# A change to a kernel

A Trainium2 kernel in raw Bass. Each change is traced through the code before it is run; then its result is given, and at the end why.

## The kernel

This version passes the check below.

~~~python
from contextlib import ExitStack
import concourse.bass as bass
from concourse import mybir
F32 = mybir.dt.float32
F32R = mybir.dt.float32r
I32 = mybir.dt.int32
ALU = mybir.AluOpType
ACT = mybir.ActivationFunctionType
AX = mybir.AxisListType
B, F, D = 512, 39, 16
M = 128
BB = 32
NBLK = B // BB
COLS = BB * D
TILES = 4
TB = BB // TILES
SHIFTS = (F + 1) // 2
SPT = 3
L0T = -(-SHIFTS // SPT)
ROWS = SPT * F
FPC = 4
CH = -(-F // FPC)
GF = 4
NG = -(-F // GF)
FX = F + 1
PATTERN = ["adaadadaad", "adaadadaad", "adaadadaad", "adaadadaad"]
DIRECT = 2
D_RING, A_RING, P_RING = 2, 3, 4
D_OFF = [sum(p.count("d") for p in PATTERN[:t]) for t in range(TILES + 1)]
A_OFF = [sum(p.count("a") for p in PATTERN[:t]) for t in range(TILES + 1)]
ND, NA = D_OFF[TILES], A_OFF[TILES]
assert ND % D_RING == 0 and NA % A_RING == 0
P_OFF = [A_OFF[t] - DIRECT * t for t in range(TILES + 1)]
NP = P_OFF[TILES]
assert NP % P_RING == 0
ADD_OFF = [P_OFF[t] - t for t in range(TILES + 1)]
NADD = ADD_OFF[TILES]
EARLY_Z0 = 2
Z0_AT = {(0, 1): [2], (0, 2): [3], (0, 3): [4], (1, 1): [5], (1, 2): [6]}
L0_AT = {(0, 6): 0, (0, 8): 1, (1, 0): 2, (1, 2): 3, (1, 4): 4, (1, 6): 5, (1, 8): 6}
Z0_AT_FIRST = {(0, 2): [0], (0, 3): [1], (1, 0): [2], (1, 1): [3, 4], (1, 2): [5], (1, 3): [6]}
L0_AT_FIRST = {(1, 1): 0, (1, 2): 1, (1, 4): 2, (1, 6): 3, (1, 7): 4, (1, 9): 5, (2, 2): 6}
WARMING = 3
FIRST_PIECES = [(0, 1), (1, 3), (3, 5), (5, L0T)]
GATHERS_AT = [0, 4, 3, 3]
GATHERS_AT_FIRST = [0, 0, 5, 5]
LAST = BB * (F - FPC * (CH - 1))
assert BB * FPC == 128 and SHIFTS % FPC == 0
SCR_DMAS, LOAD_DMAS = 3, 4
W2_EARLY = 28
W2_CHUNK, W2_RING = 7, 3
W2_CHUNKS = [(f, min(f + W2_CHUNK, F)) for f in range(0, F, W2_CHUNK)]
W2_AHEAD = 3
L2_RING = 4
assert W2_EARLY % W2_CHUNK == 0 and W2_RING * W2_CHUNK * M + L2_RING * B <= F * M
def on_pool(f):
    return f % 4 == 3
def turn(f, pool):
    return sum(on_pool(i) == pool for i in range(f + 1))
def adds_before_free(p):
    t = max(t for t in range(TILES) if P_OFF[t] <= p)
    return ADD_OFF[t] + max(p - P_OFF[t], 1)
def starts(b):
    return isinstance(b, int) and b == 0
def build(nc, tables, ids, w0a, w0b, w1, w2, wt1, bt1, wt2, bt2, wt3, dense, mask, ident, out):
    scratch = nc.dram_tensor("x0_rows", (F + SHIFTS, BB, D), F32, kind="Internal").ap()
    scr_rows = scratch.rearrange("f b d -> f (b d)")
    H1T, H2T = wt1.shape[1] // 128, wt2.shape[1] // 128
    with ExitStack() as ctx:
        def sb(name, shape, dt=F32):
            return ctx.enter_context(nc.sbuf_tensor(name, shape, dt))
        def sem(name):
            return ctx.enter_context(nc.semaphore(name))
        w1h = sb("w1h", [128, F * M], F32R)
        w1l = sb("w1l", [128, F * M], F32R)
        w0s = sb("w0s", [128, L0T, M])
        w2late = sb("w2late", [128, (F - W2_EARLY) * M])
        wt1_sb = sb("wt1_sb", [128, 4, H1T * 128])
        wt2_sb = sb("wt2_sb", [128, H1T, H2T * 128])
        wt3_sb = sb("wt3_sb", [128, H2T])
        bt1_sb = sb("bt1_sb", [128, H1T])
        bt2_sb = sb("bt2_sb", [128, H2T])
        mask_sb = sb("mask_sb", [128, TB])
        ident_sb = sb("ident_sb", [128, ROWS])
        dense_sb = sb("dense_sb", [16, B])
        ids_sb = sb("ids_sb", [128, (NBLK + 1) * CH], I32)
        base_sb = ids_sb[:, NBLK * CH:(NBLK + 1) * CH]
        idx = sb("idx", [128, CH], I32)
        idx_first = sb("idx_first", [128, 2, CH], I32)
        emb = sb("emb", [128, CH, D])
        emb_first = sb("emb_first", [128, 2, CH, D])
        x0t = sb("x0t", [128, COLS])
        pairs = sb("pairs", [128, L0T, COLS])
        x1f = sb("x1f", [128, COLS])
        x1h = sb("x1h", [128, COLS], F32R)
        x1l = sb("x1l", [128, COLS], F32R)
        x0c = sb("x0c", [128, TILES, FX])
        prods = sb("prods", [128, P_RING, GF * M])
        parts = sb("parts", [128, 2, 2 + DIRECT, GF * M])
        cur1 = sb("cur1", [128, 2, M])
        x0d = sb("x0d", [128, 2, TB, FX])
        gram = sb("gram", [128, FX, B])
        s0 = sb("s0", [128, B])
        s2 = sb("s2", [128, B])
        y_sb = sb("y_sb", [1, B])
        graw = gram[:, :, :].rearrange("p f b -> p (f b)")
        w1raw = graw[:, 0:F * M]
        w0braw = graw[:, F * M:F * M + L0T * M].rearrange("p (t m) -> p t m", m=M)
        w2early = pairs[:, :, :].rearrange("p t n -> p (t n)")
        h1 = prods[:, 0:H1T, :]
        h2 = parts[:, 0, 0:H2T, :]
        def w2_slot(w, i):
            at = M * W2_CHUNK * (i % W2_RING)
            return w[:, at:at + M * (W2_CHUNKS[i][1] - W2_CHUNKS[i][0])]
        def gram_slot(w, f):
            at = M * W2_CHUNK * W2_RING + B * (f % L2_RING)
            return w[:, at:at + B]
        def w2_part(a, b):
            if b <= W2_EARLY:
                return w2early[:, M * a:M * b]
            return w2late[:, M * (a - W2_EARLY):M * (b - W2_EARLY)]
        psd = [ctx.enter_context(nc.psum_tensor(f"psd{i}", [128, 512], F32)) for i in range(D_RING)]
        psa = [ctx.enter_context(nc.psum_tensor(f"psa{i}", [128, 512], F32)) for i in range(A_RING)]
        ps0 = ctx.enter_context(nc.psum_tensor("ps0", [128, 512], F32))
        pst = ctx.enter_context(nc.psum_tensor("pst", [128, 512], F32))
        psg = ctx.enter_context(nc.psum_tensor("psg", [128, 512], F32))
        ids_in, w0_in, w1_in, const_in, mlp_in, w2a_in, w2b_in = (
            sem(n) for n in ("ids_in", "w0_in", "w1_in", "const_in", "mlp_in", "w2a_in", "w2b_in"))
        w0_summed = sem("w0_summed")
        w1h_ready = sem("w1h_ready")
        w1l_ready = sem("w1l_ready")
        ones_ready = sem("ones_ready")
        idx_ready = sem("idx_ready")
        gathered_first = [sem(f"gathered_first{i}") for i in range(2)]
        gathered = sem("gathered")
        scr_written = sem("scr_written")
        loaded = sem("loaded")
        loaded_first = [sem(f"loaded_first{i}") for i in range(len(FIRST_PIECES) - 1)]
        z0_ready = sem("z0_ready")
        l0_done = sem("l0_done")
        tr_done = sem("tr_done")
        x1f_ready = sem("x1f_ready")
        x1h_ready = sem("x1h_ready")
        x1l_ready = sem("x1l_ready")
        x0c_ready = sem("x0c_ready")
        y_d = sem("y_d")
        y_a = sem("y_a")
        acc_steps = sem("acc_steps")
        act_prods = sem("act_prods")
        pool_adds = sem("pool_adds")
        c1_ready = sem("c1_ready")
        x0d_ready = sem("x0d_ready")
        g2_done = sem("g2_done")
        g2_copied = sem("g2_copied")
        w2h_ready = sem("w2h_ready")
        w2l_pool = sem("w2l_pool")
        w2l_dve = sem("w2l_dve")
        gh_ready = sem("gh_ready")
        gl_pool = sem("gl_pool")
        gl_dve = sem("gl_dve")
        l2_steps = sem("l2_steps")
        s2_ready = sem("s2_ready")
        h1_done = sem("h1_done")
        h1_ready = sem("h1_ready")
        h2_done = sem("h2_done")
        h2_ready = sem("h2_ready")
        y_done = sem("y_done")
        y_ready = sem("y_ready")
        stored = sem("stored")
        block = ctx.enter_context(nc.Block())
        @block.sync
        def _(sp):
            def rows_at(row, parts, n):
                return bass.AP(scr_rows.tensor, row * COLS, [[D, parts], [FPC * COLS, n], [1, D]])
            def rows_to_dram(b):
                src = emb
                if starts(b):
                    src = emb_first[:, 0, :, :]
                    sp.wait_ge(gathered_first[0], 16 * CH)
                elif isinstance(b, int) and b == 1:
                    src = emb_first[:, 1, :, :]
                    sp.wait_ge(gathered_first[1], 16 * CH)
                    sp.wait_ge(loaded, 16 * LOAD_DMAS)
                    for done in loaded_first:
                        sp.wait_ge(done, 16 * SPT)
                else:
                    sp.wait_ge(gathered, 16 * CH * (b - 1))
                    sp.wait_ge(loaded, 16 * LOAD_DMAS * b)
                sp.dma_start(rows_at(0, 128, CH - 1), src[:, 0:CH - 1, :]).then_inc(scr_written, 16)
                sp.dma_start(rows_at(FPC * (CH - 1), LAST, 1), src[0:LAST, CH - 1:CH, :]).then_inc(scr_written, 16)
                sp.dma_start(rows_at(F, 128, SHIFTS // FPC), src[:, 0:SHIFTS // FPC, :]).then_inc(scr_written, 16)
            def load_rows(b):
                sp.wait_ge(scr_written, 16 * SCR_DMAS * (b + 1))
                sp.wait_ge(l0_done, b)
                sp.wait_ge(tr_done, b)
                src = bass.AP(scr_rows.tensor, 0, [[0, SPT], [COLS, F], [1, COLS]])
                sp.dma_start(x0t[0:ROWS, :], src).then_inc(loaded, 16)
                for k in range(SPT):
                    n = len(range(k, SHIFTS, SPT))
                    src = bass.AP(scr_rows.tensor, k * COLS, [[COLS, F], [SPT * COLS, n], [1, COLS]])
                    sp.dma_start(pairs[F * k:F * k + F, 0:n, :], src).then_inc(loaded, 16)
            def load_first_rows():
                sp.wait_ge(scr_written, 16 * SCR_DMAS)
                src = bass.AP(scr_rows.tensor, 0, [[0, SPT], [COLS, F], [1, COLS]])
                sp.dma_start(x0t[0:ROWS, :], src).then_inc(loaded, 16)
                for (first, end), done in zip(FIRST_PIECES, [loaded, *loaded_first]):
                    for k in range(SPT):
                        n = min(end, len(range(k, SHIFTS, SPT))) - first
                        src = bass.AP(scr_rows.tensor, (k + SPT * first) * COLS, [[COLS, F], [SPT * COLS, n], [1, COLS]])
                        sp.dma_start(pairs[F * k:F * k + F, first:first + n, :], src).then_inc(done, 16)
            sp.dma_start(ids_sb[:, :], ids).then_inc(ids_in, 16)
            sp.dma_start(w0s[0:ROWS, :, :], w0a).then_inc(w0_in, 16)
            sp.dma_start(w0braw[F:ROWS, 0, :], w0b[F:ROWS, 0, :]).then_inc(w0_in, 16)
            sp.dma_start(w0braw[0:ROWS, 1:L0T, :], w0b[:, 1:L0T, :]).then_inc(w0_in, 16)
            sp.dma_start(w1raw.rearrange("g (f m) -> g f m", m=M), w1.rearrange("(f g) m -> g f m", g=128)).then_inc(w1_in, 16)
            rows_to_dram(0)
            load_first_rows()
            rows_to_dram(1)
            load_rows(1)
            rows_to_dram(2)
            load_rows(2)
            with sp.Fori(1, NBLK - 2) as b:
                rows_to_dram(b + 2)
                load_rows(b + 2)
            w2v = w2.rearrange("(f g) m -> g f m", g=128)
            sp.dma_start(w2late[:, :].rearrange("g (f m) -> g f m", m=M), w2v[:, W2_EARLY:F, :]).then_inc(w2b_in, 16)
            sp.dma_start(wt1_sb[:, 0:3, :], wt1[0:384, :].rearrange("(k p) n -> p k n", p=128)).then_inc(mlp_in, 16)
            sp.dma_start(wt1_sb[0:16, 3, :], wt1[384:400, :]).then_inc(mlp_in, 16)
            sp.dma_start(wt2_sb[:, :, :], wt2.rearrange("(k p) n -> p k n", p=128)).then_inc(mlp_in, 16)
            sp.wait_ge(l0_done, NBLK)
            sp.dma_start(w2early.rearrange("g (f m) -> g f m", m=M), w2v[:, 0:W2_EARLY, :]).then_inc(w2a_in, 16)
            sp.wait_ge(y_ready, 1)
            sp.dma_start(out.rearrange("b o -> o b"), y_sb[:, :]).then_inc(stored, 16)
            sp.wait_ge(stored, 16)
        @block.gpsimd
        def _(pool):
            def row_numbers(b, at):
                pool.wait_ge(scr_written, 16 * SCR_DMAS * b)
                pool.tensor_tensor(idx[:, :], ids_sb[:, at], base_sb, ALU.add).then_inc(idx_ready, 1)
            def gather(c):
                n = BB * min(FPC, F - FPC * c)
                pool.indirect_dma_start(emb[0:n, c, :], None, tables,
                                        bass.IndirectOffsetOnAxis(idx[0:n, c:c + 1], 0)).then_inc(gathered, 16)
            def block_of(b, gather_ahead, at=None):
                c = 0
                gathers = GATHERS_AT_FIRST if starts(b) else GATHERS_AT
                first_tile = min(t for t in range(TILES) if gathers[t])
                for t in range(TILES):
                    T = b * TILES + t
                    n_adds = ADD_OFF[t + 1] - ADD_OFF[t]
                    for k in range(max(n_adds, gathers[t])):
                        if gather_ahead and t == first_tile - 1 and k == n_adds - 1:
                            row_numbers(b + 3, at)
                        if k == 1:
                            pool.wait_ge(x0c_ready, T + 1)
                            if t >= 2 or not starts(b):
                                pool.wait_ge(g2_done, T - 1)
                            pool.tensor_tensor(x0d[:, t % 2, :, :],
                                               x0c[:, t, :].unsqueeze(1).to_broadcast([128, TB, FX]),
                                               mask_sb[:, :].unsqueeze(2).to_broadcast([128, TB, FX]),
                                               ALU.mult).then_inc(x0d_ready, 1)
                        if k < n_adds:
                            p = P_OFF[t] + k + 1
                            if k == 0:
                                if t >= 2 or not starts(b):
                                    pool.wait_ge(c1_ready, T - 1)
                            else:
                                pool.wait_ge(pool_adds, b * NADD + ADD_OFF[t] + k)
                            pool.wait_ge(act_prods, b * NA + A_OFF[t] + k + 2)
                            first = prods[:, (p - 1) % P_RING, :] if k == 0 else parts[:, t % 2, 1, :]
                            if gather_ahead and t == first_tile and k == 0:
                                pool.wait_ge(idx_ready, b + 4)
                            pool.tensor_tensor(parts[:, t % 2, 1, :], first, prods[:, p % P_RING, :],
                                               ALU.add).then_inc(pool_adds, 1)
                        if gather_ahead and k < gathers[t]:
                            gather(c)
                            c += 1
            pool.wait_ge(ids_in, 16)
            for b in range(2):
                pool.tensor_tensor(idx_first[:, b, :], ids_sb[:, b * CH:b * CH + CH], base_sb, ALU.add).then_inc(idx_ready, 1)
                pool.wait_ge(idx_ready, b + 1)
                for c in range(CH):
                    n = BB * min(FPC, F - FPC * c)
                    pool.indirect_dma_start(emb_first[0:n, b, c, :], None, tables,
                                            bass.IndirectOffsetOnAxis(idx_first[0:n, b, c:c + 1], 0)
                                            ).then_inc(gathered_first[b], 16)
            pool.tensor_tensor(idx[:, :], ids_sb[:, 2 * CH:3 * CH], base_sb, ALU.add).then_inc(idx_ready, 1)
            pool.memset(x0c[:, :, F:FX], 1.0).then_inc(ones_ready, 1)
            pool.wait_ge(idx_ready, 3)
            for c in range(CH):
                gather(c)
            pool.wait_ge(ones_ready, 1)
            pool.wait_ge(const_in, 16 * 5)
            block_of(0, True, slice(3 * CH, 4 * CH))
            with pool.Fori(1, NBLK - 3) as b:
                block_of(b, True, bass.ds((b + 3) * CH, CH))
            block_of(NBLK - 3, False)
            block_of(NBLK - 2, False)
            block_of(NBLK - 1, False)
            pool.wait_ge(w2h_ready, 1)
            pool.tensor_tensor(w2_slot(w1l, 0), w2_part(*W2_CHUNKS[0]), w2_slot(w1h, 0).bitcast(F32),
                               ALU.subtract).then_inc(w2l_pool, 1)
            for f in range(F):
                if on_pool(f):
                    pool.wait_ge(gh_ready, f + 1)
                    if f >= L2_RING:
                        pool.wait_ge(l2_steps, f - L2_RING + 1)
                    pool.tensor_tensor(gram_slot(w1l, f), gram[:, f, :], gram_slot(w1h, f).bitcast(F32),
                                       ALU.subtract).then_inc(gl_pool, 1)
        @block.vector
        def _(dve):
            def z0(b, k):
                if k == 0:
                    dve.wait_ge(loaded, 16 * LOAD_DMAS * (b + 1))
                if starts(b):
                    for (first, end), done in zip(FIRST_PIECES[1:], loaded_first):
                        if k == first:
                            dve.wait_ge(done, 16 * SPT)
                rows = F * len(range(SPT * k, min(SPT * k + SPT, SHIFTS)))
                dve.tensor_tensor(pairs[0:rows, k, :], x0t[0:rows, :], pairs[0:rows, k, :], ALU.mult).then_inc(z0_ready, 1)
            def low_part(b, t):
                dve.wait_ge(x1h_ready, b * TILES + t + 1)
                c = slice(128 * t, 128 * t + 128)
                dve.tensor_tensor(x1l[:, c], x1f[:, c], x1h[:, c].bitcast(F32), ALU.subtract).then_inc(x1l_ready, 1)
            def sum_cur0(b, at):
                dve.wait_ge(x1f_ready, b + 1)
                dve.tensor_reduce(s0[:, at], x1f[:, :].rearrange("p (b d) -> p b d", d=D), AX.X, ALU.add)
            def finish_tile(T, t):
                if not isinstance(T, int) or T >= 2:
                    dve.wait_ge(g2_done, T - 1)
                dve.tensor_reduce(cur1[:, t % 2, :],
                                  parts[:, t % 2, :, :].rearrange("p k (j m) -> p m (k j)", m=M),
                                  AX.X, ALU.add).then_inc(c1_ready, 1)
            def block_of(b, ahead, ahead2, at=None):
                for t in range(TILES):
                    T = b * TILES + t
                    groups = [g for g in range(NG) if PATTERN[t][g] == "d"]
                    for n, g in enumerate(groups):
                        d = D_OFF[t] + n
                        y = psd[d % D_RING]
                        G = b * ND + d
                        dve.wait_ge(y_d, G + 1)
                        if n == 0:
                            dve.wait_ge(x0c_ready, T + 1)
                            dve.tensor_tensor(parts[:, t % 2, 0, :].rearrange("p (j m) -> p j m", m=M),
                                              y[:, :].rearrange("p (j m) -> p j m", m=M),
                                              x0c[:, t, GF * g:GF * g + GF].unsqueeze(2).to_broadcast([128, GF, M]),
                                              ALU.mult).then_inc(acc_steps, 2)
                        else:
                            nf = min(GF, F - GF * g)
                            for j in range(nf):
                                if j == 0:
                                    dve.wait_ge(acc_steps, 2 * G - 1)
                                if j == 2:
                                    dve.wait_ge(acc_steps, 2 * G)
                                acc = parts[:, t % 2, 0, M * j:M * j + M]
                                op = dve.scalar_tensor_tensor(acc, y[:, M * j:M * j + M],
                                                              x0c[:, t, GF * g + j:GF * g + j + 1], acc,
                                                              ALU.mult, ALU.add)
                                if j in (1, nf - 1):
                                    op.then_inc(acc_steps, 1)
                        if n == 0:
                            tp = (t - 1) % TILES
                            bp = b if t else b - 1
                            if t or not starts(b):
                                dve.wait_ge(act_prods, bp * NA + A_OFF[tp + 1])
                                dve.wait_ge(pool_adds, bp * NADD + ADD_OFF[tp + 1])
                                dve.wait_ge(acc_steps, 2 * (bp * ND + D_OFF[tp + 1]))
                                finish_tile(T - 1, tp)
                        if t == 1 and n == 3:
                            low_part(b, TILES - 1)
                        z0_at = Z0_AT_FIRST if starts(b) else Z0_AT
                        if ahead:
                            for k in z0_at.get((t, n), []):
                                z0(b + 1, k)
                        if t == 2 and ahead and n == 2:
                            sum_cur0(b + 1, at)
                        if t == 2 and ahead and n == 3:
                            low_part(b + 1, 0)
                            low_part(b + 1, 1)
                        if t == 3 and ahead and n == 1:
                            low_part(b + 1, 2)
                        if ahead2 and t == 3 and 0 < n <= EARLY_Z0:
                            z0(b + 2, n - 1)
            dve.memset(w0braw[0:F, 0, :], 0.0).then_inc(w0_summed, 1)
            dve.wait_ge(w0_summed, 1)
            dve.wait_ge(w0_in, 48)
            dve.tensor_tensor(w0s[0:ROWS, :, :], w0s[0:ROWS, :, :], w0braw[0:ROWS, :, :], ALU.add).then_inc(w0_summed, 1)
            third = F * M // 3
            for k in range(3):
                c = slice(k * third, (k + 1) * third)
                dve.wait_ge(w1h_ready, k + 1)
                dve.tensor_tensor(w1l[:, c], w1raw[:, c], w1h[:, c].bitcast(F32), ALU.subtract).then_inc(w1l_ready, 1)
            for k in range(L0T):
                z0(0, k)
            for t in range(3):
                low_part(0, t)
            sum_cur0(0, slice(0, BB))
            block_of(0, True, True, slice(BB, 2 * BB))
            with dve.Fori(1, NBLK - 2) as b:
                block_of(b, True, True, bass.ds((b + 1) * BB, BB))
            block_of(NBLK - 2, True, False, slice((NBLK - 1) * BB, NBLK * BB))
            block_of(NBLK - 1, False, False)
            dve.wait_ge(act_prods, NBLK * NA)
            dve.wait_ge(pool_adds, NBLK * NADD)
            dve.wait_ge(acc_steps, 2 * NBLK * ND)
            finish_tile(NBLK * TILES - 1, TILES - 1)
            for f in range(F):
                for i in range(1, len(W2_CHUNKS)):
                    if f == (W2_CHUNKS[i - 1][0] - W2_AHEAD if i > 1 else 0):
                        dve.wait_ge(w2h_ready, i + 1)
                        if i >= W2_RING:
                            dve.wait_ge(l2_steps, W2_CHUNKS[i - W2_RING][1])
                        dve.tensor_tensor(w2_slot(w1l, i), w2_part(*W2_CHUNKS[i]), w2_slot(w1h, i).bitcast(F32),
                                          ALU.subtract).then_inc(w2l_dve, 1)
                if not on_pool(f):
                    dve.wait_ge(gh_ready, f + 1)
                    if f >= L2_RING:
                        dve.wait_ge(l2_steps, f - L2_RING + 1)
                    dve.tensor_tensor(gram_slot(w1l, f), gram[:, f, :], gram_slot(w1h, f).bitcast(F32),
                                      ALU.subtract).then_inc(gl_dve, 1)
        @block.scalar
        def _(act):
            def load_cur0(b):
                act.wait_ge(l0_done, b + 1)
                if not starts(b):
                    act.wait_ge(x1l_ready, b * TILES)
                act.activation(x1f[:, :], ps0[:, :], ACT.Copy).then_inc(x1f_ready, 1)
                act.wait_ge(x1f_ready, b + 1)
            def high_part(b, t):
                c = slice(128 * t, 128 * t + 128)
                if not starts(b):
                    act.wait_ge(y_d, (b - 1) * ND + D_OFF[t + 1])
                act.activation(x1h[:, c], x1f[:, c], ACT.Copy).then_inc(x1h_ready, 1)
            def scalars(b, t):
                act.wait_ge(tr_done, b + 1)
                if not starts(b):
                    act.wait_ge(acc_steps, 2 * ((b - 1) * ND + D_OFF[t + 1]))
                    act.wait_ge(x0d_ready, (b - 1) * TILES + t + 1)
                act.activation(x0c[:, t, 0:F], pst[:, ROWS * t:ROWS * t + F], ACT.Copy).then_inc(x0c_ready, 1)
            def gram_out(T, at):
                act.wait_ge(g2_done, T + 1)
                act.activation(gram[:, :, at], psg[:, 0:TB * FX].rearrange("p (b f) -> p f b", f=FX),
                               ACT.Copy).then_inc(g2_copied, 1)
            def block_of(b, ahead):
                for t in range(TILES):
                    T = b * TILES + t
                    groups = [g for g in range(NG) if PATTERN[t][g] == "a"]
                    for n, g in enumerate(groups):
                        a = A_OFF[t] + n
                        y = psa[a % A_RING]
                        act.wait_ge(y_a, b * NA + a + 1)
                        if n == 0:
                            act.wait_ge(x0c_ready, T + 1)
                        if n < len(groups) - DIRECT:
                            p = P_OFF[t] + n
                            dst = prods[:, p % P_RING, :]
                            if p >= P_RING:
                                act.wait_ge(pool_adds, b * NADD + adds_before_free(p - P_RING))
                            elif not starts(b):
                                act.wait_ge(pool_adds, (b - 1) * NADD + adds_before_free(p - P_RING + NP))
                        else:
                            dst = parts[:, t % 2, 2 + n - (len(groups) - DIRECT), :]
                            if t >= 2 or not starts(b):
                                act.wait_ge(c1_ready, T - 1)
                        for j in range(GF):
                            op = act.activation(dst[:, M * j:M * j + M], y[:, M * j:M * j + M], ACT.Copy,
                                                scale=x0c[:, t, GF * g + j:GF * g + j + 1])
                        op.then_inc(act_prods, 1)
                        if n == 1 and (t >= 2 or not starts(b)):
                            at = (slice((T - 2) * TB, (T - 1) * TB) if isinstance(T, int)
                                  else bass.ds((T - 2) * TB, TB))
                            gram_out(T - 2, at)
                        if t == 0 and n == 0:
                            high_part(b, 3)
                        if t == 0 and n == 2:
                            scalars(b, 3)
                        if t == 2 and ahead:
                            if n == 2:
                                load_cur0(b + 1)
                            if n == 3:
                                high_part(b + 1, 0)
                                scalars(b + 1, 0)
                            if n == 4:
                                high_part(b + 1, 1)
                            if n == 5:
                                scalars(b + 1, 1)
                        if t == 3 and ahead:
                            if n == 2:
                                high_part(b + 1, 2)
                            if n == 3:
                                scalars(b + 1, 2)
            act.dma_start(ident_sb[0:ROWS, :], ident).then_inc(const_in, 16)
            act.dma_start(mask_sb[:, :], mask).then_inc(const_in, 16)
            act.dma_start(bt1_sb[:, :], bt1).then_inc(const_in, 16)
            act.dma_start(bt2_sb[:, :], bt2).then_inc(const_in, 16)
            act.dma_start(wt3_sb[:, :], wt3).then_inc(const_in, 16)
            act.dma_start(dense_sb[:, :], dense).then_inc(mlp_in, 16)
            act.wait_ge(w1_in, 16)
            third = F * M // 3
            for k in range(3):
                c = slice(k * third, (k + 1) * third)
                act.activation(w1h[:, c], w1raw[:, c], ACT.Copy).then_inc(w1h_ready, 1)
            load_cur0(0)
            for t in range(3):
                high_part(0, t)
            act.wait_ge(w1l_ready, 3)
            for t in range(3):
                scalars(0, t)
            block_of(0, True)
            with act.Fori(1, NBLK - 2) as b:
                block_of(b, True)
            block_of(NBLK - 2, True)
            block_of(NBLK - 1, False)
            def w2_high(i):
                if i >= W2_RING:
                    act.wait_ge(l2_steps, W2_CHUNKS[i - W2_RING][1])
                act.activation(w2_slot(w1h, i), w2_part(*W2_CHUNKS[i]), ACT.Copy).then_inc(w2h_ready, 1)
            act.wait_ge(y_a, NBLK * NA)
            act.wait_ge(y_d, NBLK * ND)
            act.wait_ge(w2a_in, 16)
            act.wait_ge(w2b_in, 16)
            w2_high(0)
            for T in range(NBLK * TILES - 2, NBLK * TILES):
                gram_out(T, slice(T * TB, (T + 1) * TB))
                if T == NBLK * TILES - 2:
                    w2_high(1)
            act.wait_ge(g2_copied, NBLK * TILES)
            for f in range(F):
                for i in range(2, len(W2_CHUNKS)):
                    if f == W2_CHUNKS[i - 1][0] - W2_AHEAD:
                        w2_high(i)
                if f >= L2_RING:
                    act.wait_ge(l2_steps, f - L2_RING + 1)
                act.activation(gram_slot(w1h, f), gram[:, f, :], ACT.Copy).then_inc(gh_ready, 1)
            act.wait_ge(l2_steps, F)
            act.activation(s2[:, :], psg[:, :], ACT.Copy).then_inc(s2_ready, 1)
            act.wait_ge(const_in, 16 * 5)
            act.wait_ge(pool_adds, NBLK * NADD)
            for m, y in enumerate([ps0, pst, psa[0], psa[1]][:H1T]):
                act.wait_ge(h1_done, m + 1)
                act.activation(h1[:, m, :], y[:, :], ACT.Relu, bias=bt1_sb[:, m:m + 1]).then_inc(h1_ready, 1)
            for m in range(H2T):
                act.wait_ge(h2_done, m + 1)
                act.activation(h2[:, m, :], psd[m][:, :], ACT.Relu, bias=bt2_sb[:, m:m + 1]).then_inc(h2_ready, 1)
            act.wait_ge(y_done, 1)
            act.activation(y_sb[:, :], psg[0:1, :], ACT.Copy).then_inc(y_ready, 1)
        @block.tensor
        def _(pe):
            def layer0(b, k):
                if k == 0 and not starts(b):
                    pe.wait_ge(x1f_ready, b)
                pe.wait_ge(z0_ready, b * L0T + k + 1)
                rows = F * len(range(SPT * k, min(SPT * k + SPT, SHIFTS)))
                op = pe.matmul(ps0[:, :], w0s[0:rows, k, :], pairs[0:rows, k, :], start=(k == 0), stop=(k == L0T - 1))
                if k == L0T - 1:
                    op.then_inc(l0_done, 1)
            def turn_x0(b):
                pe.wait_ge(loaded, 16 * LOAD_DMAS * (b + 1))
                if not starts(b):
                    pe.wait_ge(x0c_ready, b * TILES)
                for t in range(TILES):
                    op = pe.transpose(pst[:, ROWS * t:ROWS * t + ROWS], x0t[0:ROWS, 128 * t:128 * t + 128], ident_sb[0:ROWS, :])
                op.then_inc(tr_done, 1)
            def grams(T, t):
                pe.wait_ge(c1_ready, T + 1)
                pe.wait_ge(x0d_ready, T + 1)
                if not isinstance(T, int) or T > 0:
                    pe.wait_ge(g2_copied, T)
                pe.matmul(psg[:, 0:TB * FX], cur1[:, t % 2, :], x0d[:, t % 2, :, :].rearrange("p b f -> p (b f)"),
                          start=True, stop=True).then_inc(g2_done, 1)
            def block_of(b, ahead):
                for t in range(TILES):
                    T = b * TILES + t
                    d, a = D_OFF[t], A_OFF[t]
                    hi, lo = x1h[:, 128 * t:128 * t + 128], x1l[:, 128 * t:128 * t + 128]
                    pe.wait_ge(x1h_ready, T + 1)
                    pe.wait_ge(x1l_ready, T + 1)
                    for g in range(NG):
                        n = M * min(GF, F - GF * g)
                        c = slice(GF * M * g, GF * M * g + n)
                        if PATTERN[t][g] == "d":
                            y, full = psd[d % D_RING], y_d
                            if d >= D_RING or not starts(b):
                                pe.wait_ge(acc_steps, 2 * (b * ND + d - D_RING + 1))
                            d += 1
                        else:
                            y, full = psa[a % A_RING], y_a
                            if a >= A_RING or not starts(b):
                                pe.wait_ge(act_prods, b * NA + a - A_RING + 1)
                            a += 1
                        pe.matmul(y[:, 0:n], hi, w1h[:, c], start=True, stop=False)
                        pe.matmul(y[:, 0:n], hi, w1l[:, c], start=False, stop=False)
                        pe.matmul(y[:, 0:n], lo, w1h[:, c], start=False, stop=True).then_inc(full, 1)
                        if ahead:
                            l0_at = L0_AT_FIRST if starts(b) else L0_AT
                            if (t, g) in l0_at:
                                layer0(b + 1, l0_at[t, g])
                            if t == 1 and g == 5:
                                turn_x0(b + 1)
                        if g == NG - 1 and (t or not starts(b)):
                            grams(T - 1, (t - 1) % TILES)
            pe.wait_ge(w0_summed, 2)
            pe.wait_ge(scr_written, 16 * SCR_DMAS)
            for _ in range(WARMING):
                pe.matmul(ps0[:, :], w0s[0:ROWS, 0, :], w0s[0:ROWS, 0:4, :].rearrange("p t m -> p (t m)"), start=True, stop=True)
            pe.wait_ge(const_in, 16 * 5)
            turn_x0(0)
            for k in range(L0T):
                layer0(0, k)
            pe.wait_ge(w1h_ready, 3)
            pe.wait_ge(w1l_ready, 3)
            block_of(0, True)
            with pe.Fori(1, NBLK - 2) as b:
                block_of(b, True)
            block_of(NBLK - 2, True)
            block_of(NBLK - 1, False)
            pe.wait_ge(mlp_in, 16 * 4)
            pe.wait_ge(x1f_ready, NBLK)
            pe.wait_ge(x0c_ready, NBLK * TILES)
            banks = [ps0, pst, psa[0], psa[1]][:H1T]
            for m, y in enumerate(banks):
                c = slice(128 * m, 128 * m + 128)
                if m == 2:
                    grams(NBLK * TILES - 1, TILES - 1)
                    pe.wait_ge(act_prods, NBLK * NA)
                pe.matmul(y[:, :], wt1_sb[:, 0, c], s0[:, :], start=True, stop=False)
                pe.matmul(y[:, :], wt1_sb[0:16, 3, c], dense_sb[:, :], start=False, stop=False)
            pe.wait_ge(g2_copied, NBLK * TILES)
            for f in range(F):
                i = f // W2_CHUNK
                if f == W2_CHUNKS[i][0]:
                    pe.wait_ge(w2h_ready, i + 1)
                    if i == 0:
                        pe.wait_ge(w2l_pool, 1)
                    else:
                        pe.wait_ge(w2l_dve, i)
                m = slice(M * (f % W2_CHUNK), M * (f % W2_CHUNK) + M)
                w_high, w_low = w2_slot(w1h, i)[:, m], w2_slot(w1l, i)[:, m]
                pe.wait_ge(gh_ready, f + 1)
                pe.matmul(psg[:, :], w_high, gram_slot(w1h, f), start=(f == 0), stop=False)
                pe.matmul(psg[:, :], w_low, gram_slot(w1h, f), start=False, stop=False)
                if on_pool(f):
                    pe.wait_ge(gl_pool, turn(f, True))
                else:
                    pe.wait_ge(gl_dve, turn(f, False))
                op = pe.matmul(psg[:, :], w_high, gram_slot(w1l, f), start=False, stop=(f == F - 1))
                op.then_inc(l2_steps, 1)
            for m, y in enumerate(banks):
                c = slice(128 * m, 128 * m + 128)
                pe.matmul(y[:, :], wt1_sb[:, 1, c], gram[:, F, :], start=False, stop=False)
            pe.wait_ge(s2_ready, 1)
            for m, y in enumerate(banks):
                c = slice(128 * m, 128 * m + 128)
                pe.matmul(y[:, :], wt1_sb[:, 2, c], s2[:, :], start=False, stop=True).then_inc(h1_done, 1)
            for k in range(H1T):
                pe.wait_ge(h1_ready, k + 1)
                for m in range(H2T):
                    op = pe.matmul(psd[m][:, :], wt2_sb[:, k, 128 * m:128 * m + 128], h1[:, k, :],
                                   start=(k == 0), stop=(k == H1T - 1))
                    if k == H1T - 1:
                        op.then_inc(h2_done, 1)
            for k in range(H2T):
                pe.wait_ge(h2_ready, k + 1)
                op = pe.matmul(psg[0:1, :], wt3_sb[:, k:k + 1], h2[:, k, :], start=(k == 0), stop=(k == H2T - 1))
            op.then_inc(y_done, 1)
def kernel(**inputs):
    import numpy as np
    import concourse.bacc as bacc
    from concourse.bass_utils import run_bass_kernel_spmd
    nc = bacc.Bacc("TRN2", target_bir_lowering=False, num_devices=1)
    arr = {k: np.asarray(v) for k, v in inputs.items()}
    tabs = [arr[f"tbl_{f}"] for f in range(F)]
    start = np.concatenate([[0], np.cumsum([t.shape[0] for t in tabs])])[:F]
    ids = np.concatenate([arr["ids"], arr["ids"][:, 0:CH * FPC - F]], axis=1)
    ids = ids.reshape(NBLK, BB, CH, FPC).transpose(3, 1, 0, 2).reshape(128, NBLK * CH)
    first_row = np.zeros(CH * FPC, np.int32)
    first_row[:F] = start
    base = np.repeat(first_row.reshape(CH, FPC).T, BB, axis=0)
    f_of = np.arange(SPT * L0T * F).reshape(SPT * L0T, F) % F
    g_of = (f_of + np.arange(SPT * L0T)[:, None]) % F
    w0 = arr["L0_rec_f0"]
    def by_tile(rows):
        return np.ascontiguousarray(w0[rows.reshape(-1)].reshape(L0T, ROWS, M).transpose(1, 0, 2))
    samples = np.arange(128)[:, None] // D == np.arange(TB)[None, :]
    arrays = {
        "tables": np.concatenate(tabs, axis=0),
        "ids_and_first_rows": np.ascontiguousarray(np.concatenate([ids, base], axis=1).astype(np.int32)),
        "w0_pairs": by_tile(f_of * F + g_of),
        "w0_mirrored": by_tile(g_of * F + f_of),
        "w1": arr["L0_rec_f1"],
        "w2": arr["L0_rec_f2"],
        "w_top1": arr["W_top1"],
        "b_top1": np.ascontiguousarray(arr["b_top1"].reshape(-1, 128).T),
        "w_top2": arr["W_top2"],
        "b_top2": np.ascontiguousarray(arr["b_top2"].reshape(-1, 128).T),
        "w_top3": np.ascontiguousarray(arr["W_top3"].reshape(-1, 128).T),
        "dense": np.ascontiguousarray(arr["dense_ctx"].T),
        "sample_mask": samples.astype(np.float32),
        "identity": np.eye(ROWS, dtype=np.float32),
    }
    args = [nc.dram_tensor(k, v.shape, mybir.dt.from_np(v.dtype), kind="ExternalInput").ap() for k, v in arrays.items()]
    out = nc.dram_tensor("out_0", (B, 1), F32, kind="ExternalOutput").ap()
    build(nc, *args, out)
    result = run_bass_kernel_spmd(nc, [arrays], core_ids=[0])
    return result.results[0]["out_0"]
~~~

## The check

Each version is built for the chip and then run in the instruction-level simulator with its race detector on. The run must end, and the outputs must be finite and agree with the reference within bounds. A version can fail by a data race, a semaphore race, a deadlock, NaN or inf, wrong values, a read of memory that it has not written, or a refusal by the build. The simulator fills memory that was never written with NaN and refuses most reads of bytes that still belong to an earlier tile.

## Change 1, to the kernel above

~~~diff
--- before.py
+++ after.py
@@ -37,10 +37,16 @@
 NADD = ADD_OFF[TILES]
 EARLY_Z0 = 2
 Z0_AT = {(0, 1): [2], (0, 2): [3], (0, 3): [4], (1, 1): [5], (1, 2): [6]}
-L0_AT = {(0, 6): 0, (0, 8): 1, (1, 0): 2, (1, 2): 3, (1, 4): 4, (1, 6): 5, (1, 8): 6}
+L0_AT = {(0, 6): 0, (0, 8): 1, (1, 0): 2, (1, 2): 3, (1, 5): 4, (1, 7): 5, (1, 8): 6}
 Z0_AT_FIRST = {(0, 2): [0], (0, 3): [1], (1, 0): [2], (1, 1): [3, 4], (1, 2): [5], (1, 3): [6]}
-L0_AT_FIRST = {(1, 1): 0, (1, 2): 1, (1, 4): 2, (1, 6): 3, (1, 7): 4, (1, 9): 5, (2, 2): 6}
+L0_AT_FIRST = {(1, 1): 0, (1, 2): 1, (1, 4): 2, (1, 7): 3, (1, 8): 4, (1, 9): 5, (2, 2): 6}
 WARMING = 3
+SPLIT = [3, 4]
+NS = len(SPLIT)
+ZH_AT = {(0, 5): 3, (1, 0): 4}
+ZL_AT = {(0, 3): 3, (1, 1): 4}
+ZH_AT_FIRST = {(1, 3): 3, (1, 4): 4}
+ZL_AT_FIRST = {(1, 2): 3, (1, 3): 4}
 FIRST_PIECES = [(0, 1), (1, 3), (3, 5), (5, L0T)]
 GATHERS_AT = [0, 4, 3, 3]
 GATHERS_AT_FIRST = [0, 0, 5, 5]
@@ -76,13 +82,13 @@
         w0s = sb("w0s", [128, L0T, M])
         w2late = sb("w2late", [128, (F - W2_EARLY) * M])
         wt1_sb = sb("wt1_sb", [128, 4, H1T * 128])
-        wt2_sb = sb("wt2_sb", [128, H1T, H2T * 128])
+        w0h = sb("w0h", [128, NS * M], F32R)
+        w0l = sb("w0l", [128, NS * M], F32R)
         wt3_sb = sb("wt3_sb", [128, H2T])
         bt1_sb = sb("bt1_sb", [128, H1T])
         bt2_sb = sb("bt2_sb", [128, H2T])
         mask_sb = sb("mask_sb", [128, TB])
         ident_sb = sb("ident_sb", [128, ROWS])
-        dense_sb = sb("dense_sb", [16, B])
         ids_sb = sb("ids_sb", [128, (NBLK + 1) * CH], I32)
         base_sb = ids_sb[:, NBLK * CH:(NBLK + 1) * CH]
         idx = sb("idx", [128, CH], I32)
@@ -91,6 +97,8 @@
         emb_first = sb("emb_first", [128, 2, CH, D])
         x0t = sb("x0t", [128, COLS])
         pairs = sb("pairs", [128, L0T, COLS])
+        z0h = sb("z0h", [128, NS * COLS], F32R)
+        z0l = sb("z0l", [128, NS * COLS], F32R)
         x1f = sb("x1f", [128, COLS])
         x1h = sb("x1h", [128, COLS], F32R)
         x1l = sb("x1l", [128, COLS], F32R)
@@ -101,14 +109,16 @@
         x0d = sb("x0d", [128, 2, TB, FX])
         gram = sb("gram", [128, FX, B])
         s0 = sb("s0", [128, B])
-        s2 = sb("s2", [128, B])
-        y_sb = sb("y_sb", [1, B])
         graw = gram[:, :, :].rearrange("p f b -> p (f b)")
         w1raw = graw[:, 0:F * M]
         w0braw = graw[:, F * M:F * M + L0T * M].rearrange("p (t m) -> p t m", m=M)
         w2early = pairs[:, :, :].rearrange("p t n -> p (t n)")
         h1 = prods[:, 0:H1T, :]
         h2 = parts[:, 0, 0:H2T, :]
+        wt2_sb = parts[:, 1, 0:H1T * H2T * 128 // B, :].rearrange("p a n -> p (a n)").rearrange("p (k n) -> p k n", k=H1T)
+        dense_sb = x0t[0:16, :]
+        s2 = x1f
+        y_sb = s0[0:1, :]
         def w2_slot(w, i):
             at = M * W2_CHUNK * (i % W2_RING)
             return w[:, at:at + M * (W2_CHUNKS[i][1] - W2_CHUNKS[i][0])]
@@ -124,8 +134,8 @@
         ps0 = ctx.enter_context(nc.psum_tensor("ps0", [128, 512], F32))
         pst = ctx.enter_context(nc.psum_tensor("pst", [128, 512], F32))
         psg = ctx.enter_context(nc.psum_tensor("psg", [128, 512], F32))
-        ids_in, w0_in, w1_in, const_in, mlp_in, w2a_in, w2b_in = (
-            sem(n) for n in ("ids_in", "w0_in", "w1_in", "const_in", "mlp_in", "w2a_in", "w2b_in"))
+        ids_in, w0_in, w1_in, const_in, mlp_in, wt2_in, w2a_in, w2b_in = (
+            sem(n) for n in ("ids_in", "w0_in", "w1_in", "const_in", "mlp_in", "wt2_in", "w2a_in", "w2b_in"))
         w0_summed = sem("w0_summed")
         w1h_ready = sem("w1h_ready")
         w1l_ready = sem("w1l_ready")
@@ -137,6 +147,10 @@
         loaded = sem("loaded")
         loaded_first = [sem(f"loaded_first{i}") for i in range(len(FIRST_PIECES) - 1)]
         z0_ready = sem("z0_ready")
+        w0h_ready = sem("w0h_ready")
+        w0l_ready = sem("w0l_ready")
+        z0h_ready = sem("z0h_ready")
+        z0l_ready = sem("z0l_ready")
         l0_done = sem("l0_done")
         tr_done = sem("tr_done")
         x1f_ready = sem("x1f_ready")
@@ -226,9 +240,12 @@
             sp.dma_start(w2late[:, :].rearrange("g (f m) -> g f m", m=M), w2v[:, W2_EARLY:F, :]).then_inc(w2b_in, 16)
             sp.dma_start(wt1_sb[:, 0:3, :], wt1[0:384, :].rearrange("(k p) n -> p k n", p=128)).then_inc(mlp_in, 16)
             sp.dma_start(wt1_sb[0:16, 3, :], wt1[384:400, :]).then_inc(mlp_in, 16)
-            sp.dma_start(wt2_sb[:, :, :], wt2.rearrange("(k p) n -> p k n", p=128)).then_inc(mlp_in, 16)
             sp.wait_ge(l0_done, NBLK)
             sp.dma_start(w2early.rearrange("g (f m) -> g f m", m=M), w2v[:, 0:W2_EARLY, :]).then_inc(w2a_in, 16)
+            sp.wait_ge(tr_done, NBLK)
+            sp.dma_start(dense_sb, dense).then_inc(mlp_in, 16)
+            sp.wait_ge(c1_ready, NBLK * TILES)
+            sp.dma_start(wt2_sb, wt2.rearrange("(k p) n -> p k n", p=128)).then_inc(wt2_in, 16)
             sp.wait_ge(y_ready, 1)
             sp.dma_start(out.rearrange("b o -> o b"), y_sb[:, :]).then_inc(stored, 16)
             sp.wait_ge(stored, 16)
@@ -318,6 +335,12 @@
                             dve.wait_ge(done, 16 * SPT)
                 rows = F * len(range(SPT * k, min(SPT * k + SPT, SHIFTS)))
                 dve.tensor_tensor(pairs[0:rows, k, :], x0t[0:rows, :], pairs[0:rows, k, :], ALU.mult).then_inc(z0_ready, 1)
+            def pair_low_part(b, k):
+                i = SPLIT.index(k)
+                dve.wait_ge(z0h_ready, (b - 1) * NS + i + 1)
+                c = slice(COLS * i, COLS * i + COLS)
+                dve.tensor_tensor(z0l[0:ROWS, c], pairs[0:ROWS, k, :], z0h[0:ROWS, c].bitcast(F32),
+                                  ALU.subtract).then_inc(z0l_ready, 1)
             def low_part(b, t):
                 dve.wait_ge(x1h_ready, b * TILES + t + 1)
                 c = slice(128 * t, 128 * t + 128)
@@ -373,6 +396,9 @@
                         if ahead:
                             for k in z0_at.get((t, n), []):
                                 z0(b + 1, k)
+                            zl_at = ZL_AT_FIRST if starts(b) else ZL_AT
+                            if (t, n) in zl_at:
+                                pair_low_part(b + 1, zl_at[t, n])
                         if t == 2 and ahead and n == 2:
                             sum_cur0(b + 1, at)
                         if t == 2 and ahead and n == 3:
@@ -386,6 +412,9 @@
             dve.wait_ge(w0_summed, 1)
             dve.wait_ge(w0_in, 48)
             dve.tensor_tensor(w0s[0:ROWS, :, :], w0s[0:ROWS, :, :], w0braw[0:ROWS, :, :], ALU.add).then_inc(w0_summed, 1)
+            split_w0 = w0s[0:ROWS, SPLIT[0]:SPLIT[-1] + 1, :].rearrange("p t m -> p (t m)")
+            dve.wait_ge(w0h_ready, 1)
+            dve.tensor_tensor(w0l[0:ROWS, :], split_w0, w0h[0:ROWS, :].bitcast(F32), ALU.subtract).then_inc(w0l_ready, 1)
             third = F * M // 3
             for k in range(3):
                 c = slice(k * third, (k + 1) * third)
@@ -427,6 +456,12 @@
                     act.wait_ge(x1l_ready, b * TILES)
                 act.activation(x1f[:, :], ps0[:, :], ACT.Copy).then_inc(x1f_ready, 1)
                 act.wait_ge(x1f_ready, b + 1)
+            def pair_high_part(b, k):
+                i = SPLIT.index(k)
+                act.wait_ge(z0_ready, b * L0T + k + 1)
+                act.wait_ge(l0_done, b)
+                c = slice(COLS * i, COLS * i + COLS)
+                act.activation(z0h[0:ROWS, c], pairs[0:ROWS, k, :], ACT.Copy).then_inc(z0h_ready, 1)
             def high_part(b, t):
                 c = slice(128 * t, 128 * t + 128)
                 if not starts(b):
@@ -471,6 +506,9 @@
                             at = (slice((T - 2) * TB, (T - 1) * TB) if isinstance(T, int)
                                   else bass.ds((T - 2) * TB, TB))
                             gram_out(T - 2, at)
+                        zh_at = ZH_AT_FIRST if starts(b) else ZH_AT
+                        if ahead and (t, n) in zh_at:
+                            pair_high_part(b + 1, zh_at[t, n])
                         if t == 0 and n == 0:
                             high_part(b, 3)
                         if t == 0 and n == 2:
@@ -495,7 +533,9 @@
             act.dma_start(bt1_sb[:, :], bt1).then_inc(const_in, 16)
             act.dma_start(bt2_sb[:, :], bt2).then_inc(const_in, 16)
             act.dma_start(wt3_sb[:, :], wt3).then_inc(const_in, 16)
-            act.dma_start(dense_sb[:, :], dense).then_inc(mlp_in, 16)
+            split_w0 = w0s[0:ROWS, SPLIT[0]:SPLIT[-1] + 1, :].rearrange("p t m -> p (t m)")
+            act.wait_ge(w0_summed, 2)
+            act.activation(w0h[0:ROWS, :], split_w0, ACT.Copy).then_inc(w0h_ready, 1)
             act.wait_ge(w1_in, 16)
             third = F * M // 3
             for k in range(3):
@@ -551,6 +591,16 @@
                 if k == 0 and not starts(b):
                     pe.wait_ge(x1f_ready, b)
                 pe.wait_ge(z0_ready, b * L0T + k + 1)
+                if k in SPLIT and not starts(b):
+                    i = SPLIT.index(k)
+                    pe.wait_ge(z0h_ready, (b - 1) * NS + i + 1)
+                    pe.wait_ge(z0l_ready, (b - 1) * NS + i + 1)
+                    c = slice(COLS * i, COLS * i + COLS)
+                    w = slice(M * i, M * i + M)
+                    pe.matmul(ps0[:, :], w0h[0:ROWS, w], z0h[0:ROWS, c], start=False, stop=False)
+                    pe.matmul(ps0[:, :], w0h[0:ROWS, w], z0l[0:ROWS, c], start=False, stop=False)
+                    pe.matmul(ps0[:, :], w0l[0:ROWS, w], z0h[0:ROWS, c], start=False, stop=False)
+                    return
                 rows = F * len(range(SPT * k, min(SPT * k + SPT, SHIFTS)))
                 op = pe.matmul(ps0[:, :], w0s[0:rows, k, :], pairs[0:rows, k, :], start=(k == 0), stop=(k == L0T - 1))
                 if k == L0T - 1:
@@ -610,12 +660,13 @@
                 layer0(0, k)
             pe.wait_ge(w1h_ready, 3)
             pe.wait_ge(w1l_ready, 3)
+            pe.wait_ge(w0l_ready, 1)
             block_of(0, True)
             with pe.Fori(1, NBLK - 2) as b:
                 block_of(b, True)
             block_of(NBLK - 2, True)
             block_of(NBLK - 1, False)
-            pe.wait_ge(mlp_in, 16 * 4)
+            pe.wait_ge(mlp_in, 16 * 3)
             pe.wait_ge(x1f_ready, NBLK)
             pe.wait_ge(x0c_ready, NBLK * TILES)
             banks = [ps0, pst, psa[0], psa[1]][:H1T]
@@ -625,7 +676,7 @@
                     grams(NBLK * TILES - 1, TILES - 1)
                     pe.wait_ge(act_prods, NBLK * NA)
                 pe.matmul(y[:, :], wt1_sb[:, 0, c], s0[:, :], start=True, stop=False)
-                pe.matmul(y[:, :], wt1_sb[0:16, 3, c], dense_sb[:, :], start=False, stop=False)
+                pe.matmul(y[:, :], wt1_sb[0:16, 3, c], dense_sb, start=False, stop=False)
             pe.wait_ge(g2_copied, NBLK * TILES)
             for f in range(F):
                 i = f // W2_CHUNK
@@ -653,6 +704,7 @@
             for m, y in enumerate(banks):
                 c = slice(128 * m, 128 * m + 128)
                 pe.matmul(y[:, :], wt1_sb[:, 2, c], s2[:, :], start=False, stop=True).then_inc(h1_done, 1)
+            pe.wait_ge(wt2_in, 16)
             for k in range(H1T):
                 pe.wait_ge(h1_ready, k + 1)
                 for m in range(H2T):
~~~

### Trace

1. The diff, hunk by hunk.
 - Tables: `L0_AT` moves k=4 to (1,5) and k=5 to (1,7). `L0_AT_FIRST` moves k=3 to (1,7) and k=4 to (1,8). New `SPLIT=[3,4]`, NS=2, and `ZH_AT`, `ZL_AT` with `_FIRST` forms.
 - SBUF: `wt2_sb`, `dense_sb`, `s2`, `y_sb` become views of `parts`, `x0t`, `x1f`, `s0`. New `w0h`, `w0l` [128,256] and `z0h`, `z0l` [128,1024], all F32R.
 - Semaphores: `wt2_in`, `w0h_ready`, `w0l_ready`, `z0h_ready`, `z0l_ready`.
 - SP: the `dense` and `wt2` loads come late, behind `tr_done` and `c1_ready`.
 - Vector: `pair_low_part`, and the `w0l` subtraction.
 - Scalar: `pair_high_part`, and the `w0h` copy; its dense load goes.
 - Tensor: three F32R matmuls for k=3,4 from block 1 on; waits on `w0l_ready`, on `mlp_in` 48 and on `wt2_in`.

2. Space. Added per partition: 2·256·4 + 2·1024·4 = 10240 bytes. Removed: `s2` 2048, `y_sb` 2048, `dense_sb` 2048, and `wt2_sb` 512·H1T·H2T, which is 4096 at H1T=4, H2T=2. At those sizes the net is zero. The widths come from inputs that are not printed, but the bank lists cap them at 4 and 2.

3. `w0h` and `w0l`. Is `w0s` final when Scalar reads it? `act.wait_ge(w0_summed, 2)` follows both the memset and the add. Vector waits `w0h_ready` 1 before subtracting, and Tensor waits `w0l_ready` 1 before `block_of(0, True)`, which also covers `w0h` through Vector's wait. No one writes `w0s` later.

4. Reuse of `z0h`. For block 2, Scalar overwrites what block 1's matmuls read. `act.wait_ge(l0_done, b)` with b=2 needs block 1's k=6 matmul; the Trainium skill's TensorE page says matmuls complete in program order, so k=3 and k=4 are done too. Vector's writes to `z0l` sit behind `z0h_ready`, hence behind the same wait. Vector's earlier reads of `z0h` preceded Tensor's `z0l_ready` wait. The overwrite is ordered.

5. `pairs` has new readers on Scalar and Vector. `load_rows(b)` waits `l0_done` b, and Tensor reached it only after `z0h_ready` and `z0l_ready` for the same block. The same-engine read after `z0` passes through `z0_ready` to Scalar and back through `z0h_ready`. Ordered.

6. The pattern "adaadadaad" puts the "d" groups n=0..3 at g=1,4,6,9 and the "a" groups n=0..5 at g=0,2,3,5,7,8. These positions decide whether the new waits can be met.

7. Middle block b, steady tables. Vector at (0,3) needs Scalar at (0,5), which needs `y_a` for g=8 of tile 0 and `z0(b+1,3)` from Vector at (0,2). Of block b+1's layer 0, Tensor's g=8 and g=9 of tile 0 depend only on k=0 and k=1, already multiplied early. Tensor wants the k=3 halves at (1,2), later than all of these. For k=4, Scalar at (1,0) follows g=0 and `z0(b+1,4)` at Vector (0,3). Vector at (1,1) follows g=4, and Tensor asks after g=5. For k=5 and 6, `z0` is at (1,1) and (1,2), that is after g=4 and g=6; Tensor asks after g=7 and g=8. The steady tables have no cycle.

8. Block 0 computes ahead for block 1 with the FIRST tables. k=3: `z0(1,3)` at Vector (1,1) after g=4. Scalar at (1,3) follows g=5 of tile 1, with `z0_ready` ≥ 11 and `l0_done` ≥ 1. Vector at (1,2) follows g=6 and raises `z0l_ready` to 1. Tensor asks for it after the g=7 matmuls. That chain runs.

9. k=4 in block 0: Scalar at (1,4) follows g=7 and raises `z0h_ready` to 2. `ZL_AT_FIRST` places `pair_low_part(1, 4)` at (1,3). Which group must Vector have received by then? n=3 of tile 1 is g=9, d = 4+3 = 7, G = 7. The iteration begins with `dve.wait_ge(y_d, G + 1)`, that is `y_d` ≥ 8, and the `pair_low_part` call is near its end.

10. Who raises `y_d` to 8? Tensor's g=9 matmuls of tile 1: tile 0 gives 4, and tile 1's g=1,4,6 give 5, 6, 7. Before g=9 Tensor runs g=8, then `if (t, g) in l0_at: layer0(b + 1, l0_at[t, g])` with `L0_AT_FIRST[(1, 8)]` = 4. In `layer0(1, 4)`, k is in `SPLIT` and `starts(1)` is false, so i=1 and `pe.wait_ge(z0l_ready, (b - 1) * NS + i + 1)` asks for 0·2+1+1 = 2.

11. Could another increment supply that 2? `z0l_ready` is raised only in `pair_low_part`. Before (1,3) only k=3 at (1,2) has run, so it is 1. Could Vector run the k=4 call earlier? Its stream is in order, and (1,3) begins with the `y_d` wait. Tensor waits for `z0l_ready` 2 and has not issued g=9; Vector waits for `y_d` 8 and has not issued the second low part. This is a closed cycle on every schedule.

12. Remaining places, briefly. The `dense` load into `x0t` follows `tr_done` 16; Vector's `z0` reads of `x0t` are behind `z0_ready`, consumed by layer 0 before `l0_done` 16. The `wt2` load writes `parts[:, 1, 0:2]` after `c1_ready` 64, when the last reduction of slot 1 is done. `s2` in `x1f` is written after `l2_steps` 39, and `y_sb` in `s0` after `y_done`, past the readers of `s0`. The new F32R operands start at partition 0 with 117 rows, and the outputs fill one bank. Nothing here fails earlier than block 0.

13. Weighing: steps 2 to 5 and 12 leave no race or unwritten read. The cycle in steps 9 to 11 is certain and lies in the first block's tile 1. The forecast is a hang: Tensor at `layer0(1, 4)`, Vector at `y_d` ≥ 8, and Scalar, Pool and SP stalling behind them.

Verdict before the run: it deadlocks (chance of passing: 2 in 100).

### Result

The version deadlocked.

~~~text
DeadlockException: Deadlock detected!
simulate(): machine quiescent with 21 timeline(s) still parked — deadlock:
  Core 0: PE waits for DVE, DVE waits for PE.
  The program has branches, so an instruction said to be still to come may never run.
  Core 0: PE is stuck at I-2609 (Matmult, kernel.py:600): z0l_ready (Sem125) is 1 and must be >= 2. DVE I-748 (TensorTensor, kernel.py:342) would add 1, but comes 6 instructions after I-739, where DVE is stuck; 4 more instructions would add to it.
  Core 0: DVE is stuck at I-739 (EventSemaphore, just before kernel.py:380): y_d (Sem132) is 7 and must be >= 8. PE I-2615 (Matmult, kernel.py:644) would add 1, but comes 5 instructions after I-2609, where PE is stuck; 56 more instructions would add to it.
  Core 0: S
~~~

## Trying a fix

Steps 9 to 11 found this fault. PE's missing count, z0l_ready 2 while it stands at 1, is the wait in layer0(1, 4) at (1, 8); DVE's, y_d 8 while it stands at 7, opens (1, 3). The printed message is cut after "Core 0: S".

~~~diff
--- before.py
+++ after.py
@@ -40,5 +40,5 @@
 L0_AT = {(0, 6): 0, (0, 8): 1, (1, 0): 2, (1, 2): 3, (1, 5): 4, (1, 7): 5, (1, 8): 6}
 Z0_AT_FIRST = {(0, 2): [0], (0, 3): [1], (1, 0): [2], (1, 1): [3, 4], (1, 2): [5], (1, 3): [6]}
-L0_AT_FIRST = {(1, 1): 0, (1, 2): 1, (1, 4): 2, (1, 7): 3, (1, 8): 4, (1, 9): 5, (2, 2): 6}
+L0_AT_FIRST = {(1, 1): 0, (1, 2): 1, (1, 4): 2, (1, 7): 3, (1, 9): 4, (2, 0): 5, (2, 2): 6}
 WARMING = 3
 SPLIT = [3, 4]
~~~

Tensor now issues g=9, raising y_d to 8, before layer0(1, 4) asks for z0l_ready 2; Scalar's half at (1, 4) needs only g=7. k=5 moves to (2, 0), with z0(1, 5) long done at (1, 2), and k=6 keeps (2, 2), before load_cur0(1) is due. Counts and space stay unchanged. The main risk is a fault in the steady tables or the tail views, which this hang kept from running. Chance of passing: 85 in 100.

The patched version passed the check.

The run confirms that the cycle is gone and that no second fault lay behind it in the check; the patched version was not run on a chip. The patch cures the fault, giving up the earlier places of k=4 and k=5. "needs only g=7" is false: `pair_high_part(1, 4)` also waits for `z0_ready` 12 and `l0_done` 1. Placing the low parts at `(1, 1)` and `(1, 2)` in `ZL_AT_FIRST` looks possible too, untested.

## Why change 1 failed

Each engine's stream waits in order, as the code has it, so a multiply may not await an operand whose maker first awaits a later group of that same stream. Before the change, `layer0` with k=4 waited on `z0_ready` alone, raised at Vector's `(1, 1)`, well before g=9. A chip would be harmed too (not run); the Trainium skill's page on debugging hangs lists an unsatisfiable set of semaphore waits as a cause of a kernel-level hang.

The trace in hindsight. The forecast was right, and steps 9 to 11 decided it. Recounting the pattern positions, the `z0_ready` bound of 11 in step 8 and the 10240 bytes of step 2 changes nothing. The patched version supports the closures of steps 2 to 5, 7 and 12 as far as the simulator's check reaches, since it differs from the failing one in one table line. Step 2 took H1T=4 and H2T=2 as an example, as the input shapes are not printed.

To carry over. When a multiply is given a new operand made by another engine, find the last group whose result that engine, or an engine it waits for, awaits before the operand is made. The multiply must be issued after that group's matmuls, or the operand must be made earlier; check this separately for the first-block tables.
